# A change to a kernel

A Trainium2 kernel in raw Bass for eight cores. Each change is traced through the code before it is run; then its result is given, and at the end why.

## The inputs

The reference program's inputs, by name, type and shape, before any split over the cores:

~~~text
L0_attn_hidden_states: float32 [16, 2048, 1024]
L0_attn_Wq: float32 [1024, 1024]
L0_attn_bq: float32 [1024]
L0_attn_Wk: float32 [1024, 1024]
L0_attn_bk: float32 [1024]
L0_attn_Wv: float32 [1024, 1024]
L0_attn_bv: float32 [1024]
L0_attn_Wo: float32 [1024, 1024]
L0_attn_bo: float32 [1024]
L0_attn_rel_k: float32 [41, 64]
L0_attn_rel_v: float32 [41, 64]
L0_ffn_rhs: float32 [1024, 1024]
L1_attn_Wq: float32 [256, 1024]
L1_attn_Wk: float32 [256, 1024]
L1_attn_Wv: float32 [1024, 1024]
L1_attn_Wo: float32 [1024, 1024]
L1_attn_gamma: float32 [16]
L1_attn_beta: float32 [16]
L1_ffn_w_gate: float32 [4096, 1024]
L1_ffn_w_up: float32 [4096, 1024]
L1_ffn_w_down: float32 [1024, 4096]
~~~

## The kernel

This version passes the check below. Parts that the changes do not touch are left out, as marked.

~~~python
import numpy as np
import ml_dtypes
from contextlib import ExitStack
import concourse.bass as bass
import concourse.mybir as mybir
from concourse.bass_utils import run_bass_kernel_spmd
F32 = mybir.dt.float32
BF16 = mybir.dt.bfloat16
F8 = mybir.dt.float8e4
ALU = mybir.AluOpType
AT = mybir.ActivationFunctionType
AX = mybir.AxisListType
AP = bass.AP
T, D = 2048, 1024
NCORES = 8
NSEQ = 2
NT = T // 128
NTILE = NSEQ * NT
# ... lines 19 to 35 left out
    def sem(self, name):
        if name not in self.named:
            self.named[name] = self.nc.alloc_semaphore(name=name)
        return self.named[name]
# ... lines 40 to 45 left out
    def sbuf(self, stack, name, shape, dt):
        return stack.enter_context(self.nc.sbuf_tensor(name, shape, dt))
# ... lines 48 to 124 left out
def phase_qkv(pr, t):
    nc, d = pr.nc, pr.d
    with ExitStack() as ps:
# ... lines 128 to 179 left out
        NG = NTILE // 4
        with nc.Block() as blk:
# ... lines 182 to 199 left out
            def sp_prog(s):
# ... lines 201 to 248 left out
                for G in range(NG):
# ... lines 250 to 255 left out
                    for r in range(4):
# ... lines 257 to 265 left out
                        for p in (2 * r, 2 * r + 1):
                            n = G * 8 + p
                            cols = slice(qt * 512, (qt + 1) * 512)
# ... lines 269 to 280 left out
                n = NG * 8
                s.wait_ge(c_bg, 96)
                for i in range(2):
# ... lines 284 to 289 left out
                    s.wait_ge(xq_st[i], 16 * NG // 2)
            blk.sync(sp_prog)
            def pe_prog(pe):
# ... lines 293 to 309 left out
                for G in range(NG):
# ... lines 311 to 336 left out
            def act_prog(a):
                def norm(g):
# ... lines 339 to 344 left out
                    a.activation(xnb[g % 2][:], xt[g % 3][:], AT.Identity, bias=nmr[:, g:g + 1],
                                 scale=rstd[:, g:g + 1]).then_inc(xnb_ok, 1)
# ... lines 347 to 362 left out
                for G in range(NG):
# ... lines 364 to 385 left out
            def dve_prog(v):
# ... lines 387 to 392 left out
                def norm(g):
                    c = slice(g, g + 1)
# ... lines 395 to 397 left out
                    v.tensor_scalar(nmr[:, c], mv[:, 2 * g:2 * g + 1], -1.0, rstd[:, c],
                                    ALU.mult, ALU.mult).then_inc(rstd_ok, 1)
                    v.tensor_scalar(xn[:], xt[g % 3][:], mv[:, 2 * g:2 * g + 1], rstd[:, c], ALU.subtract, ALU.mult)
# ... lines 401 to 403 left out
                    v.tensor_scalar(t["ls0"][:, c], amax[:, c], 1e-12, 1.0 / 127.0, ALU.max, ALU.mult)
# ... lines 405 to 407 left out
                    v.tensor_scalar(xs[:], xn[:], rq[:, c], MAGIC, ALU.mult, ALU.add)
# ... lines 409 to 416 left out
                def rhs_scale():
                    v.drain()
                    v.tensor_scalar(rcol[:, 0:NK], rcol[:, 0:NK], 1e-12, 1.0 / 127.0, ALU.max, ALU.mult)
                    v.drain()
                    v.reciprocal(rcol[:, NK:2 * NK], rcol[:, 0:NK]).then_inc(r_max, 1)
                def rhs_round(k):
# ... lines 423 to 429 left out
                    v.tensor_tensor(rsq[:], rst[q % 2][:], rinv[:], ALU.mult).then_inc(r_use, 1)
# ... lines 431 to 451 left out
                for G in range(NG):
# ... lines 453 to 488 left out
def phase_attn(pr, t):
# ... lines 490 to 502 left out
    FILL0_AT = [-1] * 10 + [k for k in range(5, 16) for _ in range(2)]
    FILL_AT = [k for k in range(31, 39) for _ in range(2)] + [k for k in range(45, 53) for _ in range(2)]
    with ExitStack() as ps:
# ... lines 506 to 525 left out
        sc = [pr.psum(ps, f"b_sc{i}", [128, 1024]) for i in range(2)]
# ... lines 527 to 549 left out
        bd_ok, fin_ok, o_st = pr.sem("b_bd_ok"), pr.sem("b_fin_ok"), pr.sem("b_o_st")
        with nc.Block() as blk:
# ... lines 552 to 595 left out
            def sp_prog(s):
# ... lines 597 to 647 left out
                def inverse(P):
# ... lines 649 to 652 left out
                    if P >= 1:
                        s.wait_ge(fin_ok, 4 * P)
# ... lines 655 to 668 left out
                def store(P):
                    s.wait_ge(fin_ok, 4 * (P + 1))
# ... lines 671 to 711 left out
            def pe_prog(pe):
                def scores(u):
# ... lines 714 to 716 left out
                    q0 = qt * 512
# ... lines 718 to 724 left out
                    kc = slice(ci * 128, ci * 128 + 128)
                    split = min(max(ci * 128 - q0, 0), 512)
                    first = True
                    for tab, a, b in ((k40[i], 0, split), (k0[i], split, 512)):
                        if a < b:
                            for h in range(2):
                                hr = slice(64 * h, 64 * h + 64)
                                ins = pe.matmul(sc[u % 2][:, h * 512 + a:h * 512 + b], tab[hr, kc],
                                                qq[i][hr, q0 + a:q0 + b], start=first, stop=False,
                                                skip_group_check=True, tile_position=(64 * h, 0))
                            first = False
                    for h in range(2):
                        s_ = sc[u % 2][:, h * 512:(h + 1) * 512]
                        tb = tt[i][h]
                        for b in (ci, ci + 1, ci - 1):
# ... lines 740 to 742 left out
                            c = b * 128 - q0
# ... lines 744 to 746 left out
                            elif b == ci + 1:
                                ins = pe.matmul(s_[96:128, c:c + 32], tb[:, base:base + 32], t["ident"][:, 0:32],
                                                start=False, stop=False, skip_group_check=True, tile_position=(0, 96))
                            else:
                                ins = pe.matmul(s_[0:32, c + 96:c + 128], tb[:, base + 160:base + 192],
                                                t["ident"][:, 96:128], start=False, stop=False, skip_group_check=True,
                                                tile_position=(0, 0))
                    ins.then_inc(qk_ok, 1)
                def values(u):
# ... lines 756 to 764 left out
                    for h, dv in ((0, t["dva"]), (1, t["dvb"])):
                        tile = u // 16
                        o_ = oo[2 * (tile % 2) + h]
                        if ci == 0 and h == 0:
# ... lines 769 to 774 left out
                            if qt == 0 and P >= 2:
                                pe.wait_ge(fin_ok, 4 * (P - 1))
# ... lines 777 to 787 left out
                def rel(P, n):
                    i, h, half = P % 2, n // 2, n % 2
                    hr = slice(64 * h, 64 * h + 64)
# ... lines 791 to 798 left out
                    for j in range(8):
                        b = half * 8 + j
                        ins = pe.matmul(relb[n % 2][:, j * NREL:(j + 1) * NREL], qq[i][hr, b * 128:(b + 1) * 128],
                                        t["rkd"][hr, :], start=True, stop=True, tile_position=(64 * h, 0))
# ... lines 803 to 812 left out
                def band(P, qt):
# ... lines 814 to 817 left out
                    if qt >= 2:
                        pe.wait_ge(fin_ok, 4 * P + qt - 1)
# ... lines 820 to 842 left out
            def act_prog(a):
                for u in range(N):
# ... lines 845 to 849 left out
                    a.activation(ex[u % NA][:], sc[u % 2][:], AT.Exp, scale=0.125).then_inc(ex_ok, 1)
            blk.scalar(act_prog)
            def dve_prog(v):
# ... lines 853 to 858 left out
                def fill(P, n):
# ... lines 860 to 864 left out
                    v.scalar_tensor_tensor(tb[:, o:o + 160], t["tmask"][:], rsc[P % 2][:, h * NT + b:h * NT + b + 1], tb[:, o:o + 160],
                                           ALU.mult, ALU.add).then_inc(tf_ok, 1)
# ... lines 867 to 880 left out
                def finish(P, qt):
                    i = P % 2
                    cols = slice(qt * 512, (qt + 1) * 512)
# ... lines 884 to 891 left out
                    v.tensor_tensor(ob[:, cols], of[qt % 2][:], rz[:, cols], ALU.mult).then_inc(fin_ok, 1)
                def evac(tile):
                    P, qt = tile // 4, tile % 4
                    cols = slice(qt * 512, (qt + 1) * 512)
# ... lines 896 to 901 left out
                def scales():
# ... lines 903 to 905 left out
                    v.tensor_scalar(t["swm"][:, 0:3], t["swm"][:, 0:3], 1.0 / (D * INNER), 1e-5, ALU.mult, ALU.max)
# ... lines 907 to 909 left out
                def ternary(m, step):
                    n, j = NW + m, m // (NW // 3)
                    if step == 0:
                        v.wait_ge(wf_ld[n % 2], 16 * (n // 2 + 1))
                        v.tensor_scalar(wf[n % 2][:], wf[n % 2][:], t["sws"][:, j:j + 1], MAGIC, ALU.mult, ALU.add)
# ... lines 915 to 923 left out
                def mask(u):
# ... lines 925 to 931 left out
                    v.tensor_tensor(AP(am[(m - 1) % 3], 0, [[320, 128], [160, 2], [1, hi - lo]]),
                                    AP(ex[u % NA], lo - qt * 512, [[1024, 128], [512, 2], [1, hi - lo]]),
                                    AP(t["amask"], o, [[160, 128], [0, 2], [1, hi - lo]]), ALU.mult).then_inc(mk_ok, 1)
# ... lines 935 to 976 left out
def phase_gate(pr, t):
    nc, d = pr.nc, pr.d
    with ExitStack() as ps:
# ... lines 980 to 995 left out
        NG = NTILE // 4
        with nc.Block() as blk:
            def sp_prog(s):
# ... lines 999 to 1020 left out
                for g in range(NTILE):
# ... lines 1022 to 1026 left out
                    if g % 4 == 3 and g // 4 + 2 < NG:
# ... lines 1028 to 1058 left out
            def act_prog(a):
                for g in range(NTILE):
                    a.wait_ge(g_ev, g + 1)
                    a.activation(gm[g % 2][:], gm[g % 2][:], AT.Silu, scale=t["ls0"][:, g:g + 1]).then_inc(a_ok, 1)
            blk.scalar(act_prog)
            def dve_prog(v):
                v.wait_ge(b_ld, 32)
                def update(g):
# ... lines 1067 to 1070 left out
                    v.tensor_tensor(x1[g % 2][:], sb[g % 2][:], gm[g % 2][:], ALU.mult)
                    v.drain()
                    v.tensor_tensor(x1[g % 2][:], x1[g % 2][:], xt[g % 3][:], ALU.add).then_inc(x_ok, 1)
                for g in range(NTILE):
# ... lines 1075 to 1077 left out
                    v.tensor_tensor(gm[g % 2][:], pG[g % 2][:], rmul[:], ALU.mult).then_inc(g_ev, 1)
# ... lines 1079 to 1082 left out
def phase_lin(pr, t):
    nc, d = pr.nc, pr.d
    with ExitStack() as ps:
        uT = pr.sbuf(ps, "e_uT", [128, 8 * T], BF16)
        v1 = pr.sbuf(ps, "e_v1", [128, NT * NPAIR * 192], BF16)
        one_ok = pr.sem("e_one")
        for sq in range(NSEQ):
            lin_project(pr, t, sq, uT, v1, one_ok)
            lin_attend(pr, t, sq, uT, v1)
def lin_project(pr, t, sq, uT, v1, one_ok):
# ... lines 1093 to 1095 left out
    with ExitStack() as ps:
        wqk = pr.sbuf(ps, f"e_wqk_{sq}", [128, NK * 512], BF16)
        wv = pr.sbuf(ps, f"e_wv_{sq}", [128, NK * D], BF16)
        xt = [pr.sbuf(ps, f"e_x{i}_{sq}", [128, D], F32) for i in range(4)]
        xn = pr.sbuf(ps, f"e_xn_{sq}", [128, D], F32)
        xs = pr.sbuf(ps, f"e_xs_{sq}", [128, D], F32)
        xnb = [pr.sbuf(ps, f"e_xnb{i}_{sq}", [128, D], BF16) for i in range(2)]
        xqb = [pr.sbuf(ps, f"e_xqb{i}_{sq}", [128, D], BF16) for i in range(2)]
        xnT = [pr.sbuf(ps, f"e_xnT{i}_{sq}", [128, D], BF16) for i in range(2)]
        xqT = [pr.sbuf(ps, f"e_xqT{i}_{sq}", [128, NK * 512], BF16) for i in range(2)]
        uc = [pr.sbuf(ps, f"e_uc{i}_{sq}", [128, 512], F32) for i in range(2)]
        us = pr.sbuf(ps, f"e_us_{sq}", [128, 512], F32)
        un = [pr.sbuf(ps, f"e_un{i}_{sq}", [128, 512], F32) for i in range(2)]
        ug = pr.sbuf(ps, f"e_ug_{sq}", [128, 512], F32)
        ub = [pr.sbuf(ps, f"e_ub{i}_{sq}", [128, D], BF16) for i in range(2)]
        st6 = [pr.sbuf(ps, f"e_st{i}_{sq}", [128, 12], F32) for i in range(2)]
        small = pr.sbuf(ps, f"e_small_{sq}", [128, 8 * NT], F32)
        m32 = [pr.sbuf(ps, f"e_m32{i}_{sq}", [128, 32], F32) for i in range(2)]
        v32 = [pr.sbuf(ps, f"e_v32{i}_{sq}", [128, 32], F32) for i in range(2)]
        r32 = [pr.sbuf(ps, f"e_r32{i}_{sq}", [128, 32], F32) for i in range(2)]
# ... lines 1116 to 1118 left out
        pqk = [pr.psum(ps, f"e_pqk{i}_{sq}", [128, 512]) for i in range(2)]
# ... lines 1120 to 1124 left out
        STD, RSTD, NMR, AMAX, RQ = range(5)
# ... lines 1126 to 1136 left out
        with nc.Block() as blk:
            def pool_prog(g_):
# ... lines 1139 to 1142 left out
                for g in range(g0, gend):
                    k = k_of(g)
                    g_.wait_ge(un_ok, k + 1)
                    g_.tensor_tensor(ug[:].rearrange("p (a b) -> p a b", b=16),
                                     un[g % 2][:].rearrange("p (a b) -> p a b", b=16), gam, ALU.mult)
# ... lines 1148 to 1156 left out
            def sp_prog(s):
# ... lines 1158 to 1167 left out
                def queries(qt):
                    s.wait_ge(tu_ev, sq * NT + 4 * qt + 4)
                    s.dma_start(out=d["h_uq"].ap()[:, :, qt * 512:(qt + 1) * 512].rearrange("g p c -> p g c"),
                                in_=uT[:, 0:4 * T].rearrange("p (g c) -> p g c", c=T)[:, :, qt * 512:(qt + 1) * 512]
# ... lines 1172 to 1245 left out
            def act_prog(a):
# ... lines 1247 to 1249 left out
                def norm(g):
# ... lines 1251 to 1253 left out
                    a.activation(xnb[g % 2][:], xt[g % 4][:], AT.Identity, bias=col(NMR, g),
                                 scale=col(RSTD, g)).then_inc(xnb_ok, 1)
# ... lines 1256 to 1266 left out
                def features(g):
                    tl = g - g0
                    a.wait_ge(tu_ok, k_of(g) + 1)
                    a.copy(uT[:].rearrange("p (j c) -> p j c", c=T)[:, :, tl * 128:(tl + 1) * 128],
# ... lines 1271 to 1278 left out
                for g in range(g0, gend):
# ... lines 1280 to 1294 left out
                    a.activation(r32[g % 2][:], v32[g % 2][:], AT.Sqrt, bias=t["cst"][:, 0:1],
                                 scale=1.0 / 16.0).then_inc(sd_ok, 1)
                    if g + 3 < gend:
                        norm(g + 3)
                    if g >= g0 + 2:
                        features(g - 2)
                features(gend - 2)
                features(gend - 1)
            blk.scalar(act_prog)
            def dve_prog(v):
                def stats(g):
                    v.wait_ge(x_ld[g % 4], 16 * ((g - NTILE) // 4 + 1))
                    v.bn_stats(st6[g % 2][:, 0:6], xt[g % 4][:, 0:512])
                    v.bn_stats(st6[g % 2][:, 6:12], xt[g % 4][:, 512:1024])
                    v.drain()
                    v.bn_aggr(mvt[:, 2 * (g - g0):2 * (g - g0) + 2], st6[g % 2][:]).then_inc(mv_ok, 1)
                def norm(g):
                    v.wait_ge(std_ok, g + 1)
                    v.reciprocal(col(RSTD, g), col(STD, g))
                    v.drain()
                    v.tensor_scalar(col(NMR, g), mean(g), -1.0, col(RSTD, g), ALU.mult, ALU.mult).then_inc(rstd_ok, 1)
                    v.tensor_scalar(xn[:], xt[g % 4][:], mean(g), col(RSTD, g), ALU.subtract, ALU.mult)
                    v.drain()
                    v.tensor_reduce(col(AMAX, g), xn[:], AX.X, ALU.max, apply_absolute_value=True)
                    v.drain()
                    ls = t["ls1"][:, g - NTILE:g - NTILE + 1]
                    v.tensor_scalar(ls, col(AMAX, g), 1e-5, 1.0 / 127.0, ALU.max, ALU.mult)
                    v.drain()
                    v.reciprocal(col(RQ, g), ls)
                    v.drain()
                    v.tensor_scalar(xs[:], xn[:], col(RQ, g), MAGIC, ALU.mult, ALU.add)
                    v.drain()
                    if g >= g0 + 2:
                        v.wait_ge(tb_ok, g - 1)
                    v.tensor_scalar(xqb[g % 2][:], xs[:], MAGIC, None, ALU.subtract).then_inc(xqb_ok, 1)
                    v.drain()
                for g in range(g0, g0 + 3):
                    stats(g)
                for g in range(g0, g0 + 3):
                    norm(g)
                for g in range(g0, gend):
                    k = k_of(g)
                    v.wait_ge(pj_ok, k + 1)
                    v.tensor_reduce(m32[g % 2][:], pqk[g % 2][:].rearrange("p (a b) -> p a b", b=16), AX.X, ALU.add)
                    v.drain()
                    v.tensor_scalar(m32[g % 2][:], m32[g % 2][:], 1.0 / 16.0, None, ALU.mult)
                    v.drain()
                    v.tensor_tensor(uc[g % 2][:].rearrange("p (a b) -> p a b", b=16),
                                    pqk[g % 2][:].rearrange("p (a b) -> p a b", b=16),
                                    AP(m32[g % 2], 0, [[32, 128], [1, 32], [0, 16]]), ALU.subtract).then_inc(uc_ok, 1)
                    if g + 3 < gend:
                        stats(g + 3)
                    v.wait_ge(us_ok, k + 1)
                    if k >= 2:
                        v.wait_ge(sd_ok, k - 1)
                    v.tensor_reduce(v32[g % 2][:], us[:].rearrange("p (a b) -> p a b", b=16), AX.X, ALU.add).then_inc(v_ok, 1)
                    if g + 3 < gend:
                        norm(g + 3)
                    v.wait_ge(sd_ok, k + 1)
                    v.reciprocal(r32[g % 2][:], r32[g % 2][:])
                    v.drain()
                    if k >= 2:
                        v.wait_ge(ub_ok, k - 1)
                    v.tensor_tensor(un[g % 2][:].rearrange("p (a b) -> p a b", b=16),
                                    uc[g % 2][:].rearrange("p (a b) -> p a b", b=16),
                                    AP(r32[g % 2], 0, [[32, 128], [1, 32], [0, 16]]), ALU.mult).then_inc(un_ok, 1)
                    v.drain()
            blk.vector(dve_prog)
def lin_attend(pr, t, sq, uT, v1):
    nc, d = pr.nc, pr.d
    GRP = [(qt, g) for qt in range(4) for g in range(4)]
    NG = len(GRP)
    NS = 4 * NG
    NST = NG - 4
    b0, s0, q0 = sq * NG, sq * NS, sq * NST
    KF = 2048 + 256
    with ExitStack() as ps:
        A = [pr.sbuf(ps, f"f_a{i}_{sq}", [128, 2048], BF16) for i in range(3)]
        e4 = [pr.sbuf(ps, f"f_e{i}_{sq}", [128, 2048], F32) for i in range(3)]
        w2 = pr.sbuf(ps, f"f_w2_{sq}", [128, NK * D], BF16)
        kf = [w2[:, i * KF:(i + 1) * KF] for i in range(2)]
# ... lines 1376 to 1385 stand in the diff
        o1 = pr.sbuf(ps, f"f_o1_{sq}", [128, NK * T], BF16)
        s1 = [A[i][:, 0:D] for i in range(2)]
        sc = pr.psum(ps, f"f_sc_{sq}", [128, 2048])
        oo = pr.psum(ps, f"f_oo_{sq}", [128, 2048])
        w_ld = pr.sem("f_wld")
        uk_ld, kf_v, kf_p, kd_ok = pr.sems("f_ukld", 4), pr.sem("f_kfv"), pr.sem("f_kfp"), pr.sem("f_kd_ok")
        Sa_ok, Sd_ok = pr.sem("f_Sa_ok"), pr.sem("f_Sd_ok")
        q_ld, qf_ok, qd_ok = pr.sems("f_qld", 2), pr.sem("f_qf_ok"), pr.sem("f_qd_ok")
        qa_ok, qb_ok, sa_ok, sb_ok = pr.sem("f_qa_ok"), pr.sem("f_qb_ok"), pr.sem("f_sa_ok"), pr.sem("f_sb_ok")
        ma_ok, mb_ok, ava_ok, avb_ok = pr.sem("f_ma_ok"), pr.sem("f_mb_ok"), pr.sem("f_ava_ok"), pr.sem("f_avb_ok")
# ... lines 1396 to 1401 stand in the diff
            if tl >= 2:
                e.wait_ge(kd_ok, 12 * sq + tl - 1)
            W, ko, uo = NK * D, (tl % 2) * KF, 2 * KF + (tl % 4) * 512
            e.tensor_tensor(AP(w2, ko, [[W, 128], [128, 16], [16, 8], [1, 16]]),
                            AP(w2, uo, [[W, 128], [32, 16], [0, 8], [1, 16]]),
                            AP(w2, uo, [[W, 128], [32, 16], [1, 8], [1, 16]]), ALU.mult)
            e.tensor_tensor(AP(w2, ko + 2048, [[W, 128], [16, 16], [1, 16]]),
                            AP(w2, uo, [[W, 128], [32, 16], [1, 16]]),
                            AP(w2, uo + 8, [[W, 128], [32, 16], [1, 16]]), ALU.mult).then_inc(sem, 1)
        with nc.Block() as blk:
# ... lines 1412 to 1418 stand in the diff
                    g.wait_ge(rz_ld[n % 2], 32 * (8 * sq + n // 2 + 1))
                    for h0, r0 in ((0, 0), (1, 64)):
                        ins = g.tensor_tensor(
                            AP(o1, r0 * NK * T + 2 * gr * T + qt * 512, [[NK * T, 64], [T, 2], [1, 512]]),
# ... lines 1423 to 1428 stand in the diff
                    if tl >= 4:
                        s.wait_ge(kd_ok, 12 * sq + tl - 3)
                    s.dma_start(out=uk[tl % 4], in_=d["h_uk"].ap()[tl]).then_inc(uk_ld[tl % 4], 16)
                def queries(n):
                    if not 4 <= n < NG:
                        return
                    qt, gr = GRP[n]
# ... lines 1436 to 1448 stand in the diff
                    b = b0 + n
                    s.wait_ge(ev_a, b + 1)
                    s.wait_ge(ev_d, b + 1)
                    for r0, h0 in ((64, 0), (0, 1)):
                        s.dma_start(out=AP(d["h_z1"].ap().tensor, (b * 4 + h0) * 512, [[0, 1], [1024, 2], [1, 512]]),
                                    in_=e4[n % 3][r0:r0 + 1, :].rearrange("p (a b c) -> p a b c", b=2, c=512)[:, :, h0, :]
                                    ).then_inc(z_wr, 16)
                    s.wait_ge(z_wr, 32 * (b + 1))
                    if n >= 2:
                        s.wait_ge(zr_ok, b - 1)
                    s.dma_start(out=zc[n % 2][:], in_=AP(d["h_z1"].ap().tensor, b * 2048, [[16, 128], [1, 16]])
                                ).then_inc(z_ld, 16)
                def inverses(n):
                    b = b0 + n
                    s.wait_ge(zr_ok, b + 1)
                    s.dma_start(out=AP(d["h_rz1"].ap().tensor, b * 2048, [[16, 128], [1, 16]]), in_=zr[n % 2][:]
                                ).then_inc(zr_wr, 16)
                    s.wait_ge(zr_wr, 16 * (b + 1))
                    if n >= 2:
                        s.wait_ge(fin_ok, b - 1)
                    for h0 in range(2):
                        s.dma_start(out=rz[n % 2][64 * h0:64 * h0 + 64, :].rearrange("p (a c) -> p a c", c=512),
                                    in_=AP(d["h_rz1"].ap().tensor, (b * 4 + h0) * 512, [[0, 64], [1024, 2], [1, 512]])
                                    ).then_inc(rz_ld[n % 2], 16)
                for tl in range(12):
                    keys(tl)
                s.wait_ge(kd_ok, 12 * sq + 12)
                s.dma_start(out=w2[:], in_=d["h_wo2"].ap()).then_inc(w_ld, 16)
                for n in range(NG):
                    queries(n + 2)
                    if n >= 1:
                        sums(n - 1)
                    if n >= 2:
                        inverses(n - 2)
                sums(NG - 1)
                inverses(NG - 2)
                inverses(NG - 1)
                for tl in range(NT):
                    k = sq * NT + tl
                    s.wait_ge(wp_ev, k + 1)
                    s.dma_start(out=d["h_s1"].ap()[sq, tl * 128:(tl + 1) * 128, :], in_=s1[tl % 2]).then_inc(s_st[tl % 2], 16)
                for i in range(2):
                    s.wait_ge(s_st[i], 16 * (NT // 2) * (sq + 1))
            blk.sync(sp_prog)
            def pe_prog(pe):
                def build(tl):
                    if tl % 3 == 2:
                        pe.wait_ge(kf_p, 4 * sq + tl // 3 + 1)
                    else:
                        pe.wait_ge(kf_v, 8 * sq + 2 * (tl // 3) + tl % 3 + 1)
                    if tl in (4, 8):
                        pe.wait_ge(Sa_ok, 3 * sq + tl // 4)
                        pe.wait_ge(Sd_ok, 3 * sq + tl // 4)
                    k_ = kf[tl % 2]
                    for g in range(4):
                        for r in range(4):
                            h = 4 * g + r
                            v_ = v1[:, (tl * NPAIR + h // 2) * 192 + 64 * (r % 2):(tl * NPAIR + h // 2) * 192 + 64 * (r % 2) + 128]
                            pe.matmul(sc[:, h * 128:(h + 1) * 128], k_[:, h * 128:(h + 1) * 128], v_,
                                      start=(tl == 0 and r == 0), stop=False, skip_group_check=True)
                        for r in range(4):
                            h = 4 * g + r
                            v_ = v1[:, (tl * NPAIR + h // 2) * 192 + 64 * (r % 2):(tl * NPAIR + h // 2) * 192 + 64 * (r % 2) + 128]
                            ins = pe.matmul(oo[32 * r:32 * r + 16, g * 128:(g + 1) * 128],
                                            k_[:, 2048 + h * 16:2048 + (h + 1) * 16], v_, start=(tl == 0 and g == 0),
                                            stop=False, skip_group_check=True, tile_position=(0, 32 * r))
                    ins.then_inc(kd_ok, 1)
                def scores(n, ci, hb):
                    qt, g = GRP[n]
                    i = 4 * n + ci
                    j = ci * 128
                    if i >= 1:
                        pe.wait_ge((sa_ok, sb_ok)[hb], s0 + i)
# ... lines 1522 to 1533 stand in the diff
                    m = n - 4
                    pe.wait_ge(qf_ok, q0 + m + 1)
                    pe.wait_ge((ev_a, ev_d)[hb], b0 + n)
                    for r in (2 * hb, 2 * hb + 1):
                        h = 4 * g + r
                        pe.matmul(oo[:, r * 512:(r + 1) * 512], S[qt - 1][:, h * 128:(h + 1) * 128],
                                  left[m % 2][:, r * 512:(r + 1) * 512], start=True, stop=False, skip_group_check=True)
                    for r in (2 * hb, 2 * hb + 1):
                        ins = pe.matmul(oo[:, r * 512:(r + 1) * 512], S8[qt - 1][32 * r:32 * r + 16, g * 128:(g + 1) * 128],
                                        q8[m % 2][32 * r:32 * r + 16, :], start=False, stop=False, skip_group_check=True,
                                        tile_position=(32 * r, 0))
                    if hb == 1:
                        ins.then_inc(qd_ok, 1)
                def values(n, ci, hb):
                    qt, g = GRP[n]
                    i = 4 * n + ci
                    j = ci * 128
                    pe.wait_ge((ma_ok, mb_ok)[hb], s0 + i + 1)
                    if ci == 0 and qt == 0 and n >= 1:
                        pe.wait_ge((ev_a, ev_d)[hb], b0 + n)
                    for r in (2 * hb, 2 * hb + 1):
                        o = ((4 * qt + ci) * NPAIR + 2 * g + r // 2) * 192 + 64 * (r % 2)
                        ins = pe.matmul(oo[:, r * 512 + j:(r + 1) * 512], v1[:, o:o + 128],
                                        A[i % 3][:, r * 512 + j:(r + 1) * 512], start=(ci == 0 and qt == 0), stop=False,
                                        skip_group_check=True)
                    ins.then_inc((ava_ok, avb_ok)[hb], 1)
                if sq >= 1:
                    pe.wait_ge(wp_ev, sq * NT)
                    pe.wait_ge(ev_d, b0)
                for tl in range(12):
                    build(tl)
                for i in range(NS + 1):
                    for hb in range(2):
                        if i < NS:
                            scores(i // 4, i % 4, hb)
                        if i >= 1:
                            if (i - 1) % 4 == 0 and i - 1 >= 16:
                                past((i - 1) // 4, hb)
                            values((i - 1) // 4, (i - 1) % 4, hb)
                pe.wait_ge(w_ld, 16 * (sq + 1))
                for tl in range(NT):
                    k_ = sq * NT + tl
                    if tl % 4 == 0:
                        pe.wait_ge(fin_ok, b0 + tl + 4)
                    if tl >= 2:
                        pe.wait_ge(wp_ev, k_ - 1)
                    for hf in range(2):
                        for k in range(NK):
                            ins = pe.matmul(sc[:, (tl % 2) * 1024 + hf * 512:(tl % 2) * 1024 + (hf + 1) * 512],
                                            o1[:, k * T + tl * 128:k * T + (tl + 1) * 128],
                                            w2[:, k * D + hf * 512:k * D + (hf + 1) * 512],
                                            start=(k == 0), stop=(k == NK - 1))
                    ins.then_inc(wp_ok, 1)
            blk.tensor(pe_prog)
            def act_prog(a):
                def evac(n):
                    a.wait_ge(ava_ok, s0 + 4 * n + 4)
                    if n >= 3:
                        a.wait_ge(fin_ok, b0 + n - 2)
                    a.copy(e4[n % 3][:, 0:1024], oo[:, 0:1024]).then_inc(ev_a, 1)
                for c in range(3):
                    a.wait_ge(kd_ok, 12 * sq + 4 * c + 4)
                    a.activation(S[c][:, 0:1024], sc[:, 0:1024], AT.Copy, scale=t["fsc"][:, 0:1]).then_inc(Sa_ok, 1)
                for i in range(NS):
                    n, ci = i // 4, i % 4
                    j = ci * 128
                    for hb, ok, av, sem in ((0, qa_ok, ava_ok, sa_ok), (1, qb_ok, avb_ok, sb_ok)):
                        a.wait_ge(ok, s0 + i + 1)
                        if i >= 3:
                            a.wait_ge(av, s0 + i - 2)
                        cols = slice(hb * 1024, (hb + 1) * 1024)
                        a.activation(A[i % 3][:, cols].rearrange("p (r c) -> p r c", c=512)[:, :, j:512],
                                     sc[:, cols].rearrange("p (r c) -> p r c", c=512)[:, :, j:512],
                                     AT.Square).then_inc(sem, 1)
                        if hb == 0 and ci == 0 and n >= 1:
                            evac(n - 1)
                evac(NG - 1)
                for tl in range(NT):
                    k = sq * NT + tl
                    a.wait_ge(wp_ok, k + 1)
                    if tl >= 2:
                        a.wait_ge(s_st[tl % 2], 16 * (sq * NT // 2 + tl // 2))
                    a.copy(s1[tl % 2], sc[:, (tl % 2) * 1024:(tl % 2 + 1) * 1024]).then_inc(wp_ev, 1)
            blk.scalar(act_prog)
            def dve_prog(v):
                def inverse(n):
                    b = b0 + n
                    v.wait_ge(z_ld, 16 * (b + 1))
                    v.tensor_scalar(zc[n % 2][:], zc[n % 2][:], 6.4e-9, None, ALU.add)
                    v.drain()
                    if n >= 2:
                        v.wait_ge(zr_wr, 16 * (b - 1))
                    v.reciprocal(zr[n % 2][:], zc[n % 2][:]).then_inc(zr_ok, 1)
                def evac(n):
                    v.wait_ge(avb_ok, s0 + 4 * n + 4)
                    if n >= 3:
                        v.wait_ge(fin_ok, b0 + n - 2)
                    v.tensor_copy(e4[n % 3][:, 1024:2048], oo[:, 1024:2048]).then_inc(ev_d, 1)
                def state(c):
                    v.wait_ge(kd_ok, 12 * sq + 4 * c + 4)
                    v.tensor_scalar(S[c][:, 1024:2048], sc[:, 1024:2048], t["fsc"][:, 0:1], None, ALU.mult)
                    for r in range(4):
                        rows = slice(32 * r, 32 * r + 16)
                        ins = v.tensor_scalar(S8[c][rows, :], oo[rows, 0:512], 4.0, None, ALU.mult)
                    ins.then_inc(Sd_ok, 1)
                def query_features(n):
# ... lines 1640 to 1646 stand in the diff
                for c in range(3):
                    for tl in range(4 * c, 4 * c + 4):
                        if tl % 3 < 2:
                            key_features(v, tl, kf_v)
                    state(c)
                for i in range(NS):
                    n, ci = i // 4, i % 4
                    j = ci * 128
                    for hb, done, sem in ((0, sa_ok, ma_ok), (1, sb_ok, mb_ok)):
                        half = A[i % 3][:, hb * 1024:(hb + 1) * 1024].rearrange("p (r c) -> p r c", c=512)[:, :, j:j + 128]
                        v.wait_ge(done, s0 + i + 1)
                        v.tensor_tensor(half, half, tri, ALU.mult).then_inc(sem, 1)
                    if ci == 0 and n >= 1:
                        evac(n - 1)
                    if ci == 1 and 4 <= n + 1 < NG:
                        query_features(n + 1)
                    if ci == 3 and n >= 1:
                        inverse(n - 1)
                evac(NG - 1)
                inverse(NG - 1)
            blk.vector(dve_prog)
def phase_ffn(pr, t):
    nc, d = pr.nc, pr.d
    NC_ = INNER // 512
    FLIP0 = 2
    with ExitStack() as ps:
        wg = pr.sbuf(ps, "g_wg", [128, NK * INNER], F8)
        wu = pr.sbuf(ps, "g_wu", [128, NK * INNER], F8)
        wd = pr.sbuf(ps, "g_wd", [128, NK * INNER], F8)
        xqT = [pr.sbuf(ps, f"g_xq{i}", [128, NK * 512], BF16) for i in range(2)]
        x1 = [pr.sbuf(ps, f"g_x1{i}", [128, D], F32) for i in range(2)]
        s1 = [pr.sbuf(ps, f"g_s1{i}", [128, D], BF16) for i in range(2)]
        sg = [pr.sbuf(ps, f"g_sg{i}", [128, 512], F32) for i in range(3)]
        gu = pr.sbuf(ps, "g_gu", [128, INNER], F32)
        hq = [pr.sbuf(ps, f"g_hq{i}", [128, INNER], BF16) for i in range(2)]
        hT = pr.sbuf(ps, "g_hT", [128, INNER], BF16)
        g1 = pr.sbuf(ps, "g_g1", [128, D], F32)
        ot = [pr.sbuf(ps, f"g_o{i}", [128, D], F32) for i in range(2)]
        sga = pr.sbuf(ps, "g_sga", [128, NTILE], F32)
        sua = pr.sbuf(ps, "g_sua", [128, NTILE], F32)
        am2 = pr.sbuf(ps, "g_am2", [128, NTILE], F32)
        hs = pr.sbuf(ps, "g_hs", [128, NTILE], F32)
        qs = pr.sbuf(ps, "g_qs", [128, NTILE], F32)
        ds = pr.sbuf(ps, "g_ds", [128, NTILE], F32)
        pgu = [pr.psum(ps, f"g_pgu{i}", [128, 512]) for i in range(4)]
        pt = [pr.psum(ps, f"g_pt{i}", [128, D], BF16) for i in range(2)]
        pd = pr.psum(ps, "g_pd", [128, D])
        gu_ld, wd_ld = pr.sems("g_guld", 4), pr.sem("g_wdld")
        quarter = lambda a, n: a.rearrange("p (k c) -> p k c", c=INNER)[:, :, n * 1024:(n + 1) * 1024]
        xq_ld, x_ld, o_st = pr.sems("g_xqld", 2), pr.sems("g_xld", 2), pr.sems("g_ost", 2)
        sc_ok = pr.sem("g_sc_ok")
        gt_ok, up_ok, sg_ok, gu_ok = pr.sem("g_gt_ok"), pr.sem("g_up_ok"), pr.sem("g_sg_ok"), pr.sem("g_gu_ok")
        qs_ok, rd_ok, hq_ok = pr.sem("g_qs_ok"), pr.sem("g_rd_ok"), pr.sem("g_hq_ok")
        tp_ok, tp_a, tp_d, dn_ok, g1_ok, ot_ok = (pr.sem("g_tp_ok"), pr.sem("g_tp_a"), pr.sem("g_tp_d"),
                                                  pr.sem("g_dn_ok"), pr.sem("g_g1_ok"), pr.sem("g_ot_ok"))
        with nc.Block() as blk:
            def sp_prog(s):
                def group(G):
                    if G >= 2:
                        s.wait_ge(up_ok, NC_ * 4 * (G - 1))
                    s.dma_start(out=xqT[G % 2][:].rearrange("p (k c) -> p k c", c=512),
                                in_=d["h_xq1"].ap()[G // 4, :, :, (G % 4) * 512:(G % 4 + 1) * 512]).then_inc(xq_ld[G % 2], 16)
                def tile(g):
                    rows = slice((g % NT) * 128, (g % NT + 1) * 128)
                    if g >= 2:
                        s.wait_ge(ot_ok, g - 1)
                    s.dma_start(out=x1[g % 2][:], in_=d["h_x1"].ap()[g // NT, rows, :]).then_inc(x_ld[g % 2], 16)
                    s.dma_start(out=s1[g % 2][:], in_=d["h_s1"].ap()[g // NT, rows, :]).then_inc(x_ld[g % 2], 16)
                group(0)
                for part in range(4):
                    for w_, n in ((wg, "h_wg8"), (wu, "h_wu8")):
                        s.dma_start(out=quarter(w_[:], part), in_=quarter(d[n].ap(), part)).then_inc(gu_ld[part], 16)
                s.dma_start(out=wd[:], in_=d["h_wd8"].ap()).then_inc(wd_ld, 16)
                group(1)
                tile(0)
                tile(1)
                for g in range(NTILE):
                    s.wait_ge(ot_ok, g + 1)
                    s.dma_start(out=d["out"].ap()[g // NT, (g % NT) * 128:(g % NT + 1) * 128, :],
                                in_=ot[g % 2][:]).then_inc(o_st[g % 2], 16)
# ... lines 1727 to 1784 left out
            def act_prog(a):
# ... lines 1786 to 1790 left out
                def close(g):
# ... lines 1792 to 1794 left out
                    a.activation(g1[:], pd[:], AT.Silu, scale=ds[:, g:g + 1]).then_inc(g1_ok, 1)
                a.wait_ge(sc_ok, 1)
                for g in range(NTILE):
                    for c in range(NC_):
# ... lines 1799 to 1802 left out
                        a.activation(sg[n % 3][:], pgu[(2 * n) % 4][:], AT.Silu, scale=sga[:, g:g + 1]).then_inc(sg_ok, 1)
# ... lines 1804 to 1806 left out
                    a.activation(gu[:], gu[:], AT.Identity, scale=qs[:, g:g + 1], bias=t["cst"][:, 1:2]).then_inc(rd_ok, 1)
# ... lines 1808 to 1813 left out
            def dve_prog(v):
# ... lines 1815 to 1819 left out
                def close(g):
# ... lines 1821 to 1824 left out
                    v.tensor_tensor(ot[g % 2][:], g1[:], s1[g % 2][:], ALU.mult)
                    v.drain()
                    v.tensor_tensor(ot[g % 2][:], ot[g % 2][:], x1[g % 2][:], ALU.add).then_inc(ot_ok, 1)
                v.tensor_scalar(sga[:], t["ls1"][:], t["swm"][:, 0:1], None, ALU.mult)
                v.tensor_scalar(sua[:], t["ls1"][:], t["swm"][:, 1:2], None, ALU.mult).then_inc(sc_ok, 1)
                v.drain()
                for g in range(NTILE):
                    c1 = slice(g, g + 1)
                    for c in range(NC_):
# ... lines 1834 to 1838 left out
                        v.tensor_tensor(gu[:, c * 512:(c + 1) * 512], pgu[(2 * n + 1) % 4][:], sg[n % 3][:],
                                        ALU.mult).then_inc(gu_ok, 1)
# ... lines 1841 to 1845 left out
                    v.tensor_tensor(am2[:, c1], am2[:, c1], sua[:, c1], ALU.mult)
                    v.drain()
                    v.tensor_scalar(ds[:, c1], am2[:, c1], 1e-5, 1.0 / 127.0, ALU.max, ALU.mult)
# ... lines 1849 to 1851 left out
                    v.tensor_tensor(qs[:, c1], hs[:, c1], sua[:, c1], ALU.mult).then_inc(qs_ok, 1)
                    v.tensor_scalar(ds[:, c1], ds[:, c1], t["swm"][:, 2:3], None, ALU.mult)
# ... lines 1854 to 1866 left out
    pr = Prog(nc, st)
# ... lines 1868 to 1918 left out
~~~

## The check

Each version is built for the chip and then run in the instruction-level simulator with its race detector on. The run must end, and the outputs must be finite and agree with the reference within bounds. A version can fail by a data race, a semaphore race, a deadlock, NaN or inf, wrong values, a read of memory that it has not written, or a refusal by the build. The simulator fills memory that was never written with NaN and refuses most reads of bytes that still belong to an earlier tile. The race detector takes semaphore waits and drains, with what follows from them, as order. Queue order serves between TensorE's matmuls and transposes, except in the row-tile case below; on another engine it does not order a compute instruction's write after an earlier compute instruction's read, whatever the distance. It also counts as data races, when nothing orders them, two engines on one PSUM bank and 32-partition quadrant, reads included; two matmuls from different row tiles of one tiling mode into one bank and quadrant; and two Pool instructions in which different Q7 cores both read or both write the same 16 partitions, the cores being counted from each operand's start partition. A wait on an engine's compute instruction covers its earlier compute instructions. Most reads of SBUF or PSUM bytes last written under another tensor's name are refused, padding included.

## Change 1, to the kernel above

~~~diff
--- before.py
+++ after.py
@@ -1376,10 +1376,12 @@
         uk = [w2[:, 2 * KF + i * 512:2 * KF + (i + 1) * 512] for i in range(4)]
         S = [pr.sbuf(ps, f"f_S{i}_{sq}", [128, 2048], BF16) for i in range(3)]
         S8 = [pr.sbuf(ps, f"f_S8{i}_{sq}", [128, 512], BF16) for i in range(3)]
-        lr = pr.sbuf(ps, f"f_lr_{sq}", [128, 8192], BF16)
+        lr = pr.sbuf(ps, f"f_lr_{sq}", [128, 6144], BF16)
         left = [lr[:, i * 2048:(i + 1) * 2048] for i in range(2)]
-        right = [lr[:, 4096 + i * 2048:4096 + (i + 1) * 2048] for i in range(2)]
+        right = lr[:, 4096:6144]
         q8 = [pr.sbuf(ps, f"f_q8{i}_{sq}", [128, 512], BF16) for i in range(2)]
+        hm = pr.sbuf(ps, f"f_hm_{sq}", [128, 4], BF16)
+        kz = [pr.sbuf(ps, f"f_kz{i}_{sq}", [128, 512], BF16) for i in range(3)]
         zc = [pr.sbuf(ps, f"f_zc{i}_{sq}", [128, 16], F32) for i in range(2)]
         zr = [pr.sbuf(ps, f"f_zr{i}_{sq}", [128, 16], F32) for i in range(2)]
         rz = [pr.sbuf(ps, f"f_rz{i}_{sq}", [128, 1024], F32) for i in range(2)]
@@ -1396,6 +1398,7 @@
         ev_a, ev_d = pr.sem("f_ev_a"), pr.sem("f_ev_d")
         z_wr, z_ld, zr_ok, zr_wr, rz_ld, fin_ok = (pr.sem("f_z_wr"), pr.sem("f_z_ld"), pr.sem("f_zr_ok"),
                                                    pr.sem("f_zr_wr"), pr.sems("f_rz_ld", 2), pr.sem("f_fin_ok"))
+        hm_ok, kz_ok = pr.sem("f_hm_ok"), pr.sem("f_kz_ok")
         wp_ok, wp_ev, s_st = pr.sem("f_wp_ok"), pr.sem("f_wp_ev"), pr.sems("f_s_st", 2)
         def key_features(e, tl, sem):
             e.wait_ge(uk_ld[tl % 4], 16 * (3 * sq + tl // 4 + 1))
@@ -1412,7 +1415,25 @@
             def pool_prog(g):
                 for tl in range(2, 12, 3):
                     key_features(g, tl, kf_p)
-                for n, (qt, gr) in enumerate(GRP):
+                def spread(i):
+                    if i >= NS:
+                        return
+                    qt, gr = GRP[i // 4]
+                    if i >= 3:
+                        g.wait_ge(qb_ok, s0 + i - 2)
+                    o = (4 + gr) * T + qt * 512 + (i % 4) * 128
+                    g.tensor_tensor(kz[i % 3][:].rearrange("p (r c) -> p r c", c=128),
+                                    AP(uT, o, [[8 * T, 128], [0, 4], [1, 128]]),
+                                    AP(hm, 0, [[4, 128], [1, 4], [0, 128]]), ALU.mult).then_inc(kz_ok, 1)
+                g.memset(hm[:], 0.0).then_inc(hm_ok, 1)
+                g.wait_ge(hm_ok, 5 * sq + 1)
+                for r in range(4):
+                    g.memset(hm[32 * r:32 * r + 32, r:r + 1], 1.0).then_inc(hm_ok, 1)
+                g.wait_ge(hm_ok, 5 * sq + 5)
+                for i in range(3):
+                    spread(i)
+                def scale(n):
+                    qt, gr = GRP[n]
                     b = b0 + n
                     g.wait_ge(ev_a, b + 1)
                     g.wait_ge(ev_d, b + 1)
@@ -1423,6 +1444,17 @@
                             AP(e4[n % 3], r0 * 2048 + h0 * 512, [[2048, 64], [1024, 2], [1, 512]]),
                             AP(rz[n % 2], r0 * 1024, [[1024, 64], [512, 2], [1, 512]]), ALU.mult)
                     ins.then_inc(fin_ok, 1)
+                for n in range(NG):
+                    if n >= 3:
+                        g.wait_ge(fin_ok, b0 + n - 2)
+                    for i in range(4 * n + 3, 4 * n + 7):
+                        spread(i)
+                    if n >= 2:
+                        g.wait_ge(kz_ok, s0 + min(4 * n + 7, NS))
+                        scale(n - 2)
+                g.wait_ge(fin_ok, b0 + NG - 2)
+                scale(NG - 2)
+                scale(NG - 1)
             blk.gpsimd(pool_prog)
             def sp_prog(s):
                 def keys(tl):
@@ -1436,13 +1468,15 @@
                     m = n - 4
                     if m >= 2:
                         s.wait_ge(qd_ok, q0 + m - 1)
+                    if m >= 1:
+                        s.wait_ge(qf_ok, q0 + m)
                     uq = d["h_uq"].ap().tensor
                     o = gr * 128 * T + qt * 512
                     for r in range(4):
                         c = slice(r * 512, (r + 1) * 512)
                         s.dma_start(out=left[m % 2][:, c], in_=AP(uq, o + 32 * r * T, [[0, 8], [T, 16], [1, 512]])
                                     ).then_inc(q_ld[m % 2], 16)
-                        s.dma_start(out=right[m % 2][:, c], in_=AP(uq, o + 32 * r * T, [[T, 8], [T, 16], [1, 512]])
+                        s.dma_start(out=right[:, c], in_=AP(uq, o + 32 * r * T, [[T, 8], [T, 16], [1, 512]])
                                     ).then_inc(q_ld[m % 2], 16)
                     s.dma_start(out=q8[m % 2][0:112, :], in_=AP(uq, o + 8 * T, [[T, 112], [1, 512]])).then_inc(q_ld[m % 2], 16)
                 def sums(n):
@@ -1522,12 +1556,11 @@
                     elif hb == 0:
                         pe.wait_ge(Sa_ok, 3 * (sq + 1))
                         pe.wait_ge(Sd_ok, 3 * (sq + 1))
+                    if hb == 0:
+                        pe.wait_ge(kz_ok, s0 + i + 1)
                     for r in (2 * hb, 2 * hb + 1):
-                        rows = slice(32 * r, 32 * r + 32)
-                        ins = pe.matmul(sc[:, r * 512 + j:(r + 1) * 512],
-                                        uT[rows, (4 + g) * T + qt * 512 + j:(4 + g) * T + qt * 512 + j + 128],
-                                        uT[rows, g * T + qt * 512 + j:g * T + (qt + 1) * 512], start=True, stop=True,
-                                        tile_position=(32 * r, 0))
+                        ins = pe.matmul(sc[:, r * 512 + j:(r + 1) * 512], kz[i % 3][:, r * 128:(r + 1) * 128],
+                                        uT[:, g * T + qt * 512 + j:g * T + (qt + 1) * 512], start=True, stop=True)
                     ins.then_inc((qa_ok, qb_ok)[hb], 1)
                 def past(n, hb):
                     qt, g = GRP[n]
@@ -1640,7 +1673,7 @@
                     qt, g = GRP[n]
                     m = n - 4
                     v.wait_ge(q_ld[m % 2], 16 * 9 * (NST // 2 * sq + m // 2 + 1))
-                    v.tensor_tensor(left[m % 2], left[m % 2], right[m % 2], ALU.mult)
+                    v.tensor_tensor(left[m % 2], left[m % 2], right, ALU.mult)
                     v.tensor_tensor(q8[m % 2][0:112, :], q8[m % 2][0:112, :], uT[0:112, g * T + qt * 512:g * T + (qt + 1) * 512],
                                     ALU.mult).then_inc(qf_ok, 1)
                 tri = AP(t["tri"], 0, [[128, 128], [0, 2], [1, 128]])
~~~

### Trace

1. Hunks in order.
   - Buffers: `lr` goes from 8192 to 6144 columns, `right` becomes one slice, and `hm` [128,4] and three `kz` [128,512] are added.
   - Semaphores `hm_ok` and `kz_ok` are added.
   - Pool: `spread`, five memsets and a reordered `scale` are added.
   - SP `queries`: a `qf_ok` wait is added, and the loads go to the single `right`.
   - PE `scores`: a `kz_ok` wait is added, and 128-row matmuls replace the row-tiled ones.
   - DVE `query_features`: reads the single `right`.

2. Space. `lr` frees 2048×2 = 4096 bytes per partition. `kz` takes 3×1024 = 3072 and `hm` takes 8 before padding, so the total shrinks. `right = lr[:, 4096:6144]` ends at the new width, and `left` still covers 0 to 4095.

3. `hm`. `g.memset(hm[:], 0.0)` raises `hm_ok` to 5·sq+1. The wait for that value also covers the earlier `key_features` on Pool. Four memsets of 1.0 follow, on partitions 32r to 32r+31, column r. Cores counted from the start partition make r=1 the work of cores 0 and 1 on partitions that cores 2 and 3 zeroed; the wait orders that pair. The four are disjoint in partitions. `g.wait_ge(hm_ok, 5 * sq + 5)` then precedes the first `spread`. Each `sq` adds exactly five, so the second pass waits for 6 and 10, starting from 5. Every byte of `hm` is written under its own name.

4. `spread` operands. `uT` has row length 8T = 16384. The largest offset is (4+3)·2048 + 3·512 + 3·128 = 16256, and 128 more ends exactly at 16384. The output view is [128,4,128], with `uT` repeated by step 0 and `hm` broadcast over the last dimension. All operands are bf16 in SBUF, with dim 0 stepping one row, so Pool may take them. All 512 columns of `kz` are written, so no stale bytes reach PE. `uT` was filled in the preceding projection block, and nothing printed in this block writes it.

5. Values. `kz[:, r*128:(r+1)*128]` holds the key rows 32r to 32r+31 and zero elsewhere. The matmul over 128 rows of `uT[:, g*T+...]` thus adds only zeros to the old 32-row product. The former four row tiles together read all 128 partitions of both operands, so those bytes are written. Multiplication by 1 or 0 is exact in bf16. The output is still `sc[:, r*512 + j:(r+1)*512]`, at most one bank, with `start=True`.

6. Can `kz` be overwritten while PE reads it? `spread(i)` for i≥3 waits `qb_ok` at s0+i-2, which is the count after `scores(i-3, 1)`. The hb=0 matmuls come earlier on the same engine and are covered. For i=3 the wait is s0+1; for i=63 it is s0+61, after scores 60. In the other direction PE waits `kz_ok` at s0+i+1 in hb=0, and hb=1 follows in PE's queue. `kz_ok` gains 64 per `sq`, equal to NS.

7. Does the mixed partitioning on Pool collide? `spread` spans 128 partitions, while the second half of `scale` starts at partition 64, where counted cores 0 to 3 serve 64 to 127. These need completion waits: the Trainium skill's GPSIMD page says consecutive Pool instructions do not order the cores.
   - n=2: spreads 11 to 14, then a wait for s0+15 (15 issued), then `scale(0)`.
   - n=3: wait for fin b0+1, spreads 15 to 18, wait for s0+19, `scale(1)`.
   - n=15: wait for b0+13, with `scale(0)` to `scale(12)` issued. Spread 63 runs, then min(67,64)=64 is waited, then `scale(13)`.
   - Tail: wait for b0+14, then `scale(14)` and `scale(15)`. These use the same core mapping as each other.
   
   Every switch between the mappings has a wait that covers all earlier Pool work.

8. Can postponing `scale` deadlock? Loop n issues spreads up to 4n+6, which needs scores 4n+3, before `scale(n-2)`. On the way, ACT and DVE run `evac(n-1)` at i=4n, needing fin b0+n-3, that is `scale(n-4)`. This was issued in loop n-2. `scale(n-2)` also needs `inverses(n-2)` from SP loop n, and that needs DVE `inverse(n-2)` at i=4n-1. Spreads reach 4n+6, so the scores exist. The next eviction, `evac(n)` at 4n+4, needs `scale(n-3)` from loop n-1. At the tail all spreads are already issued.

9. The new SP wait. In SP loop n, `queries(n+2)` has m=n-2 and waits `qf_ok` q0+n-2. That is `query_features(n+1)`, run by DVE at i=4n+1. Its loads were issued in SP loop n-1. DVE at 4n+1 has passed `inverse(n-2)` at 4n-1, whose `z_ld` came from `sums(n-2)` in SP loop n-1. Eviction at 4n needs `scale(n-4)`, whose `inverses(n-4)` came in SP loop n-2.
   - First trip with the wait: n=3, m=1, waiting for DVE at i=13. Spread 13 was issued in Pool loop 2. `scale(0)` needs `inverses(0)` in SP loop 2, where m=0 has no such wait.
   - Last: n=13, m=11, waiting for q0+11 from DVE at i=53. Spread 53 belongs to Pool loop 12, ahead of any blocked scale.
   
   The old `qd_ok` wait, for `past(n)` at PE i=4n+1, needs features already loaded and the eviction at 4n. No cycle appears.

10. Is the single `right` safe? The `qf_ok` increment sits on the q8 product, after `left[m % 2] * right` on DVE, and a wait on it covers that earlier instruction. The next DMA therefore starts after the read. It is also ordered after the earlier DMA, through the `q_ld` wait of 16·9 per use. Nine DMAs still raise each `q_ld`, and loads two groups apart are separated by `qd_ok`. The first group of `sq` = 1 uses a freshly named tensor and writes all 2048 columns, four slices of 8×16 partitions each.

11. PE neighbours. Scores keep the `sa_ok`/`sb_ok` wait for i≥1 and the `Sa_ok`/`Sd_ok` waits at i=0; no wait went away with the row tiles. Different r still use different banks of `sc`. `past` keeps its own row tiles in `oo`, one bank per r.

12. The total number of semaphores is not printed; two more names cannot be judged against the 256 on the core, of which some are reserved. No fault was found. The riskiest new access is Pool alternating 128-partition spreads with offset scales, closed by `g.wait_ge(kz_ok, s0 + min(4 * n + 7, NS))` and `g.wait_ge(fin_ok, b0 + n - 2)`. The forecast is a pass.

Verdict before the run: it passes the check (chance of passing: 87 in 100).

### Result

The version passed the check. It also gave the right result on a Trainium2 chip.

## Why change 1 passed

A near version failed with a data race:

~~~text
RaceCondition: Serialization hazard (Pool instruction with Q7 core 4 reading SBUF partitions 64-79 then Pool instruction with Q7 core 0 reading SBUF partitions 64-79): the earlier instruction is Pool instruction #605 and engine Pool is only synchronized with Pool instructions through #602 when the current instruction issues; two Q7 cores both reading, or both writing, the same 16 SBUF partitions at the same time can corrupt data and hang the Pool engine (seen on trn2 hardware). Make the Pool engine wait for the earlier instruction's completion before it issues the current one.
Earlier instruction:
[cut]
~~~

From that version to this one:

~~~diff
--- before.py
+++ after.py
@@ -1446,8 +1446,12 @@
                     ins.then_inc(fin_ok, 1)
                 for n in range(NG):
+                    if n >= 3:
+                        g.wait_ge(fin_ok, b0 + n - 2)
                     for i in range(4 * n + 3, 4 * n + 7):
                         spread(i)
                     if n >= 2:
+                        g.wait_ge(kz_ok, s0 + min(4 * n + 7, NS))
                         scale(n - 2)
+                g.wait_ge(fin_ok, b0 + NG - 2)
                 scale(NG - 2)
                 scale(NG - 1)
~~~

The change could most easily have broken where Pool goes from a `spread` (operands from partition 0, all 128 partitions) to the half of `scale` that starts at partition 64. Cores are counted from each operand's start partition, so partitions 64-79 belong to core 4 in the first and core 0 in the second.

The near version's message reports exactly that pair of reads, with Pool synchronized only through #602 and the earlier instruction at #605. Likely #605 is the last spread of a group. `g.wait_ge(qb_ok, s0 + i - 2)` in a spread proves completion only of the spread three before it, which fits the gap of three; the message as printed names no trip.

`g.wait_ge(kz_ok, s0 + min(4 * n + 7, NS))` closes it: it counts every spread issued so far, 15 at n=2 and 64 at n=15.

The other direction, scale then spread, is closed by `g.wait_ge(fin_ok, b0 + n - 2)`; a version lacking only that line was not run.

The deciding rule, two Q7 cores on the same 16 partitions, comes from the message. The GPSIMD page supports it by stating that consecutive Pool instructions are no barrier between cores.

The trace in hindsight. Step 7 decided it: it gave the two core mappings and found a completion wait at each switch, with the counts of the wait that the near version lacks; step 12 quotes its `kz_ok` line. Its counts recompute: 15 at n=2, 19 at n=3, 64 at n=15, then b0+14 in the tail.



Step 12 left the semaphore total open because the other names are not all printed; the accepted build settles that. The pass also bears out steps 8 and 9, where the delayed `scale` and the new `qf_ok` wait make no cycle, and step 5's zero-padded product, which also gave the right result on the chip.

To carry over. When Pool work over 128 partitions is interleaved with Pool work whose operands start at another partition, count the Q7 cores from each start. Then check that a completion wait or a drain covers the last earlier instruction at every switch, since a buffer-reuse wait may lag by the number of buffers.
